# A change to a kernel

A Trainium2 kernel in raw Bass. Each change is traced through the code before it is run; then its result is given, and at the end why.

## The inputs

From the reference program:

~~~python
kernel_name = 'mk_conv_attn_hybrid_d2_conv_nchw128_a9adb0'
~~~

The reference program's inputs, by name, type and shape:

~~~text
x: float32 [2, 128, 48, 48]
L0_conv_Wx: float32 [128, 128]
L0_conv_bx: float32 [128]
L0_conv_Wp: float32 [128, 128]
L0_conv_bp: float32 [128]
L0_conv_f_conv_w: float32 [64, 4]
L0_conv_f_conv_b: float32 [64]
L0_conv_f_Wd: float32 [64, 64]
L0_conv_f_bd: float32 [64]
L0_conv_f_WB: float32 [64, 64]
L0_conv_f_WC: float32 [64, 64]
L0_conv_f_Alog: float32 [64, 64]
L0_conv_f_D: float32 [64]
L0_conv_r_conv_w: float32 [64, 4]
L0_conv_r_conv_b: float32 [64]
L0_conv_r_Wd: float32 [64, 64]
L0_conv_r_bd: float32 [64]
L0_conv_r_WB: float32 [64, 64]
L0_conv_r_WC: float32 [64, 64]
L0_conv_r_Alog: float32 [64, 64]
L0_conv_r_D: float32 [64]
L1_attn_w_qkv: float32 [128, 3072]
L1_attn_w_out: float32 [1024, 128]
L1_attn_b_out: float32 [128]
L1_ffn_router_w: float32 [128, 8]
L1_ffn_router_b: float32 [8]
L1_ffn_expert_w: float32 [8, 128, 128]
L1_ffn_expert_b: float32 [8, 128]
~~~

## The kernel

This version passes the check below. Parts that the changes do not touch are left out, as marked.

~~~python
from contextlib import ExitStack
import concourse.bass as bass
from concourse import mybir
ALU = mybir.AluOpType
ACT = mybir.ActivationFunctionType
AX = mybir.AxisListType
F32 = mybir.dt.float32
F16 = mybir.dt.float16
BF16 = mybir.dt.bfloat16
ds = bass.ds
P = 128
NB = 2
L = 48 * 48
NT = L // P
TT = NB * NT
# ... lines 16 to 19 left out
TAPS = 4
NG = 4
GS = NS // NG
# ... lines 23 to 25 left out
E = 8
SCALE = float(P) ** -0.5
BANK = 512
class Mem:
    def __init__(self, nc, ctx):
        self.nc, self.ctx = nc, ctx
    def sb(self, name, shape, dt=F32):
        return self.ctx.enter_context(self.nc.sbuf_tensor(name, shape, dt))
    def ps(self, name, shape, dt=F32):
        return self.ctx.enter_context(self.nc.psum_tensor(name, shape, dt))
    def sem(self, name):
        return self.ctx.enter_context(self.nc.semaphore(name))
def weight_phase(nc, m, s, dram, heads, others):
# ... lines 39 to 41 left out
    wps = m.ps("w_ps", [P, 4, 4, P])
# ... lines 43 to 54 left out
    with nc.Block() as block:
# ... lines 56 to 63 left out
        def _(v):
            count = 0
            def link(ins):
                nonlocal count
                count += 1
                ins.then_inc(step_in, 1)
                v.wait_ge(step_in, count)
            v.wait_ge(heads_loaded, 16 * len(heads))
            for k in range(3):
                for h in range(H):
                    last = nc.vector.tensor_scalar(dT[:, k, h, :], wqkvT[:, k, h, :], wqkvT[:, k, h, 0:1],
                                                   None, ALU.subtract)
# ... lines 76 to 78 left out
            qk = wps[:, 0:2].rearrange("p a r e -> p (a r) e")
            nc.vector.tensor_reduce(ext[:, 0, :], qk, AX.X, ALU.max)
            link(nc.vector.tensor_reduce(ext[:, 1, :], qk, AX.X, ALU.min))
            nc.vector.scalar_tensor_tensor(out=big[:], in0=ext[:, 1, :], scalar=-1.0, in1=ext[:, 0, :],
                                           op0=ALU.mult, op1=ALU.max).then_inc(big_in, 1)
            v.wait_ge(all_in, 1)
            link(nc.vector.tensor_scalar(allbig[:], allbig[:], 1e-30, None, ALU.max))
            link(nc.vector.reciprocal(inv[:], allbig[:]))
            nc.vector.tensor_scalar(escale[:], allbig[:], SCALE, None, ALU.mult)
            for h in range(H):
                last = nc.vector.tensor_scalar(mn[:, h, :], wps[:, h // 4, h % 4, :], inv[:, h:h + 1], None,
                                               ALU.mult)
            link(last)
            link(nc.vector.tensor_copy(m_hi[:], mn[:].rearrange("p h e -> p (h e)")))
            nc.vector.tensor_tensor(m_lo[:], mn[:].rearrange("p h e -> p (h e)"), m_hi[:], ALU.subtract)
            v.wait_ge(w_ps, 2)
            nc.vector.tensor_copy(vo[:, :, 0:P], wps[:, 2:4].rearrange("p a r e -> p (a r) e"))
            nc.vector.memset(vo[0:1, :, P:P + 1], 1.0)
            nc.vector.tensor_copy(s["ident16"][:], s["ident"][:])
        @block.tensor
        def _(pe):
            pe.wait_ge(heads_loaded, 16 * len(heads))
            pe.wait_ge(d_in, 1)
            for h in range(H):
                mm = nc.tensor.matmul(wps[:, h // 4, h % 4, :], dT[:, 0, h, :], dT[:, 1, h, :],
                                      start=True, stop=True)
            mm.then_inc(w_ps, 1)
            for h in range(H):
                mm = nc.tensor.matmul(wps[:, 2 + h // 4, h % 4, :], dT[:, 2, h, :], wo[:, h, :],
                                      start=True, stop=True)
            mm.then_inc(w_ps, 1)
        @block.gpsimd
        def _(pool):
            pool.wait_ge(big_in, 1)
            nc.gpsimd.partition_all_reduce(allbig[:], big[:], P, bass.bass_isa.ReduceOp.max).then_inc(all_in, 1)
def stem_phase(nc, m, s):
    xin, u, xt, delta, dx = s["xin"], s["u"], s["xt"], s["delta"], s["dx"]
    par, ident = s["par"], s["ident"]
    bx, cb, bd, dd = (par[:, k:k + 1] for k in (0, 1, 2, 3))
    taps = [par[:, 4 + k:5 + k] for k in range(TAPS)]
    xg = delta
    stats = m.sb("gn_stats", [P, NB, NC, 6])
    mv = m.sb("gn_mv", [P, NB, 2])
    moments = m.sb("gn_moments", [P, NB, 2])
    group = m.sb("gn_group", [P, NB, 2])
    gvar = m.sb("gn_var", [P, NB])
# ... lines 125 to 130 stand in the diff
    group_ps = m.sem("group_ready")
    var_in = m.sem("gvar_ready")
    std_in = m.sem("gstd_ready")
    xg_in = m.sem("xg_ready")
    u_ps = m.sem("u_ps_ready")
    u_in = m.sem("u_ready")
    v_in = m.sem("conv_ready")
    xt_in = m.sem("xt_ready")
    z_ps = m.sem("z_ps_ready")
    z_abs = m.sem("z_abs_ready")
    z_used = m.sem("z_ps_used")
    z_exp = m.sem("z_exp_ready")
    u1_in = m.sem("one_plus_exp_ready")
    ln_in = m.sem("ln_ready")
    delta_in = m.sem("delta_ready")
    const_in = m.sem("stem_const")
    with nc.Block() as block:
        @block.vector
        def _(v):
            count = 0
            def link(ins):
                nonlocal count
                count += 1
                ins.then_inc(dve, 1)
                v.wait_ge(dve, count)
# ... lines 156 to 161 left out
            link(last)
            for b in range(NB):
                last = nc.vector.bn_aggr(mv[:, b, :], stats[:, b, :, :])
            link(last)
            nc.vector.tensor_copy(moments[:, :, 0], mv[:, :, 0])
            link(nc.vector.tensor_tensor(moments[:, :, 1], mv[:, :, 0], mv[:, :, 0], ALU.mult))
            nc.vector.tensor_tensor(moments[:, :, 1], moments[:, :, 1], mv[:, :, 1],
                                    ALU.add).then_inc(stats_in, 1)
            v.wait_ge(group_ps, 1)
            link(nc.vector.tensor_copy(group[:], gps[:, 0:2 * NB].rearrange("p (b k) -> p b k", b=NB)))
            link(nc.vector.tensor_tensor(gvar[:], group[:, :, 0], group[:, :, 0], ALU.mult))
            nc.vector.tensor_tensor(gvar[:], group[:, :, 1], gvar[:], ALU.subtract).then_inc(var_in, 1)
            v.wait_ge(std_in, 1)
            link(nc.vector.reciprocal(rstd[:], gvar[:]))
            for b in range(NB):
                nc.vector.tensor_scalar(xg[:, b, :], xin[:, b, :], group[:, b, 0:1], rstd[:, b:b + 1],
                                        ALU.subtract, ALU.mult).then_inc(xg_in, 1)
            for b in range(NB):
                v.wait_ge(u_in, 2 * NC * (b + 1))
                link(nc.vector.tensor_scalar(xt[:, b, :], u[:, b, 0:L], taps[0], cb, ALU.mult, ALU.add))
                for k in range(1, TAPS):
                    ins = nc.vector.scalar_tensor_tensor(out=xt[:, b, :], in0=u[:, b, k:k + L], scalar=taps[k],
                                                         in1=xt[:, b, :], op0=ALU.mult, op1=ALU.add)
                    if k < TAPS - 1:
                        link(ins)
                ins.then_inc(v_in, 1)
            for b in range(NB):
                v.wait_ge(z_exp, b + 1)
                scr = s["scratch"][:, b, :]
                link(nc.vector.tensor_scalar(scr, dx[:, b, :], 1.0, None, ALU.add))
                nc.vector.scalar_tensor_tensor(out=dx[:, b, :], in0=scr, scalar=1.0, in1=dx[:, b, :],
                                               op0=ALU.subtract, op1=ALU.subtract).then_inc(u1_in, 1)
                v.wait_ge(u1_in, b + 1)
                link(nc.vector.tensor_tensor(delta[:, b, :], delta[:, b, :], dx[:, b, :], ALU.subtract))
            for b in range(NB):
                v.wait_ge(ln_in, b + 1)
                nc.vector.tensor_tensor(delta[:, b, :], delta[:, b, :], s["scratch"][:, b, :],
                                        ALU.add).then_inc(delta_in, 1)
            v.wait_ge(delta_in, NB)
# ... lines 201 to 206 stand in the diff
            for b in range(NB):
                pe.wait_ge(xg_in, b + 1)
                for c in range(NC):
                    k = b * NC + c
                    if k >= 4:
                        pe.wait_ge(u_in, 2 * (k - 3))
                    nc.tensor.matmul(proj[:, k % 4, 0:W], s["wxT"][:], xg[:, b, c * W:(c + 1) * W],
                                     start=True, stop=True).then_inc(u_ps, 1)
            for b in range(NB):
                pe.wait_ge(xt_in, b + 1)
                for c in range(NC):
                    k = b * NC + c
                    if k < 4:
                        pe.wait_ge(u_in, 2 * NB * NC)
                    else:
                        pe.wait_ge(z_used, k - 3)
                    nc.tensor.matmul(proj[:, k % 4, 0:W], s["wd"][:], xt[:, b, c * W:(c + 1) * W],
# ... lines 224 to 229 stand in the diff
            for b in range(NB):
                for c in range(NC):
                    k = b * NC + c
                    act.wait_ge(u_ps, k + 1)
                    lo = TAPS - 1 + c * W
                    nc.scalar.activation(u[0:D2, b, lo:lo + W], proj[0:D2, k % 4, 0:W], ACT.Identity,
                                         bias=bx[0:D2]).then_inc(u_in, 1)
                    hi = TAPS - 1 + L - 1 - c * W
                    nc.scalar.activation(u[D2:P, b, hi - W + 1:hi + 1][:, ::-1], proj[D2:P, k % 4, 0:W],
                                         ACT.Identity, bias=bx[D2:P]).then_inc(u_in, 1)
            def silu(b):
                act.wait_ge(v_in, b + 1)
                nc.scalar.activation(xt[:, b, :], xt[:, b, :], ACT.Silu).then_inc(xt_in, 1)
            def exp_abs(b):
                act.wait_ge(z_abs, NC * (b + 1))
                nc.scalar.activation(dx[:, b, :], dx[:, b, :], ACT.Exp, scale=-1.0).then_inc(z_exp, 1)
            silu(0)
            for b in range(NB):
                for c in range(NC):
                    k = b * NC + c
                    act.wait_ge(z_ps, k + 1)
                    cols = slice(c * W, (c + 1) * W)
# ... lines 252 to 261 left out
            nc.scalar.activation(s["alog"][:], s["alog"][:], ACT.Exp).then_inc(const_in, 1)
# ... lines 263 to 265 left out
        def _(pool):
            nc.gpsimd.tensor_scalar(s["dd"][:], ident[:], dd, None, ALU.mult)
            nc.gpsimd.tensor_copy(s["sel"][:], s["sel32"][:])
            for b in range(NB - 1):
                pool.wait_ge(delta_in, b + 1)
                nc.gpsimd.tensor_tensor(dx[:, b, :], delta[:, b, :], xt[:, b, :], ALU.mult)
def split_phase(nc, m, s, b):
    xt, parts = s["xt"], s["parts"]
    ps = m.ps(f"bc_ps{b}", [P, 4, 2, BANK])
    rest = m.sb(f"bc_rest{b}", [P, 4, 2, W])
    ps_ready = m.sem(f"bc_ps_ready{b}")
    first = m.sem(f"first_part{b}")
# ... lines 278 to 283 left out
    def out(g, c, rows):
        return parts[rows, g, c * W:(c + 2) * W].rearrange("p (j w) -> p j w", j=2)
    with nc.Block() as block:
        @block.tensor
        def _(pe):
            for k, (g, c) in enumerate(jobs):
                if k >= 4:
                    pe.wait_ge(rest_in, k - 3)
                for j in range(2):
                    mm = nc.tensor.matmul(ps[:, k % 4, j, 0:W], s["bcw"][:, g, :],
                                          xt[:, b, (c + j) * W:(c + j + 1) * W], start=True, stop=True)
                mm.then_inc(ps_ready, 1)
        @block.scalar
        def _(act):
            def take_second(k):
                act.wait_ge(rest_in, k + 1)
                nc.scalar.copy(out(*jobs[k], slice(D2, P)), rest[D2:P, k % 4]).then_inc(second, 1)
            for k, (g, c) in enumerate(jobs):
                act.wait_ge(ps_ready, k + 1)
                nc.scalar.copy(out(g, c, slice(0, P)), ps[:, k % 4, :, 0:W]).then_inc(first, 1)
# ... lines 304 to 306 left out
        def _(v):
            rows = slice(96, P)
            for k in range(len(jobs) + 2):
                if k < len(jobs):
                    v.wait_ge(first, k + 1)
# ... lines 312 to 316 left out
                    nc.vector.tensor_tensor(rest[D2:P, k % 4], ps[D2:P, k % 4, :, 0:W],
                                            out(*jobs[k], slice(D2, P)), ALU.subtract).then_inc(rest_in, 1)
                if k >= 1 and (k - 1) % 4 == 3:
                    v.wait_ge(rest_in, k)
                    nc.vector.tensor_copy(out(*jobs[k - 1], slice(D2, P)), rest[D2:P, 3]).then_inc(own_second, 1)
                if k >= 2 and (k - 2) % 4 == 3:
                    v.wait_ge(own_second, (k - 2) // 4 + 1)
                    nc.vector.tensor_tensor(out(*jobs[k - 2], rows), rest[rows, 3], out(*jobs[k - 2], rows),
                                            ALU.subtract).then_inc(own_third, 1)
        @block.gpsimd
        def _(pool):
            rows = slice(96, P)
            for i, k in enumerate(k for k in range(len(jobs)) if k % 4 != 3):
                pool.wait_ge(second, i + 1)
                nc.gpsimd.tensor_tensor(out(*jobs[k], rows), rest[rows, k % 4], out(*jobs[k], rows),
                                        ALU.subtract).then_inc(third, 1)
def scan_phase(nc, m, s, b):
    xt, delta, dx, u = s["xt"], s["delta"], s["dx"], s["u"]
    parts, sel, aneg, state = s["parts"], s["sel"], s["aneg"], s["state"]
    bps = m.ps(f"b_ps{b}", [P, 2, BANK])
    cps = m.ps(f"c_ps{b}", [P, 2, BANK])
    da = m.ps(f"da_ps{b}", [P, 2, BANK])
    yps = m.ps(f"y_ps{b}", [P, 2, BANK])
# ... lines 340 to 358 left out
    with nc.Block() as block:
        @block.tensor
        def _(pe):
            def broadcast(c, q, n, base, ps, used, ready):
# ... lines 363 to 374 left out
                for j in range(2):
                    mm = nc.tensor.matmul(ps[:, j, 0:W], lhs[j], rhs, start=True, stop=True)
                mm.then_inc(ready, 1)
# ... lines 378 to 383 left out
            def add(c, par, n, closes=False):
                pe.wait_ge(prod_ready, n + 1)
                for j in range(2):
                    mm = nc.tensor.matmul(yps[:, c % 2, 0:W], s["ident"][:], prod[:, par, j, :],
                                          start=False, stop=closes and j == 1)
                mm.then_inc(summed, 1)
            def step(c, q, buf, n):
                first = isinstance(q, int) and q == 0
# ... lines 392 to 394 left out
                if first:
                    if c >= 1:
                        add(c - 1, 1 - par, n - 1, closes=True)
# ... lines 398 to 401 left out
                else:
                    add(c, 1 - par, n - 1)
# ... lines 404 to 408 left out
            add(NC - 1, 1, last_pair, closes=True)
        @block.scalar
        def _(act):
            def take_y(c):
                act.wait_ge(summed, (c + 1) * NPAIR)
                lo, hi = TAPS - 1 + c * W, TAPS - 1 + L - 1 - c * W
                nc.scalar.copy(u[0:D2, b, lo:lo + W], yps[0:D2, c % 2, 0:W]).then_inc(y_taken, 1)
                nc.scalar.copy(u[D2:P, b, hi - W + 1:hi + 1][:, ::-1],
                               yps[D2:P, c % 2, 0:W]).then_inc(y_taken, 1)
            def step(c, q, buf, n):
                early = isinstance(n, int) and n < 1
                for j in range(2):
                    if not early:
                        act.wait_ge(scanned, 2 * n - 1 + j)
                    nc.scalar.activation(da[:, j, 0:W], delta[:, b, c * W:(c + 1) * W], ACT.Exp,
                                         scale=aneg[:, 2 * q + j:2 * q + j + 1] if isinstance(q, int)
                                         else aneg[:, ds(2 * q + j, 1)]).then_inc(da_ready, 1)
                    if j == 0:
# ... lines 427 to 429 left out
                        nc.scalar.copy(csb[:, buf], cps[:, :, 0:W]).then_inc(c_copied, 1)
# ... lines 431 to 435 left out
        def _(v):
            def times_b(c, par, n):
                v.wait_ge(b_ready, n + 1)
                dxc = dx[:, b, c * W:(c + 1) * W].rearrange("p (o w) -> p o w", o=1).broadcast_to([P, 2, W])
                nc.vector.tensor_tensor(dbx[:, par], bps[:, :, 0:W], dxc, ALU.mult).then_inc(dbx_ready, 1)
            def step(c, q, buf, n):
# ... lines 442 to 445 left out
                for j in range(2):
# ... lines 447 to 449 left out
                    nc.vector.tensor_tensor_scan(hh[:, buf, j, :], da[:, j, 0:W], dbx[:, par, j, :],
                                                 initial if c else 0.0, ALU.mult,
                                                 ALU.add).then_inc(scanned, 1)
# ... lines 453 to 459 left out
        def _(pool):
            def step(c, q, buf, n):
# ... lines 462 to 466 left out
                nc.gpsimd.tensor_tensor(prod[:, par], hh[:, buf], csb[:, buf], ALU.mult).then_inc(prod_ready, 1)
# ... lines 468 to 470 left out
def token_phase(nc, m, s):
    t, u, xin, ident = s["t"], s["u"], s["xin"], s["ident"]
    tok_hi, tok_lo, xT_hi, xT_lo = s["tok_hi"], s["tok_lo"], s["xT_hi"], s["xT_lo"]
    tps = m.ps("t_ps", [P, 4, 4, P])
    xps = m.ps("xh_ps", [P, 4, 4, P])
    stats = m.sb("ln1_stats", [P, TT, 6])
    mv = m.sb("ln1_mv", [P, TT, 2])
    std = m.sb("ln1_std", [P, TT])
    rstd = m.sb("ln1_rstd", [P, TT])
    shift = m.sb("ln1_shift", [P, TT])
    eps = m.sb("ln1_eps", [P, 1])
    xh = m.sb("xh", [P, TT, P])
# ... lines 483 to 495 left out
    NQ = TT // 4
    def row(lo):
        return s["rows"][:, lo:lo + P].rearrange("p (o c) -> p o c", o=1).broadcast_to([P, 4, P])
    def four(k):
        return slice(4 * k, 4 * k + 4)
    with nc.Block() as block:
        @block.tensor
        def _(pe):
            for k in range(NQ + 2):
                if k < NQ:
                    if k >= 4:
                        pe.wait_ge(t_in, k - 3)
                    for r in range(4):
                        b, i = divmod(4 * k + r, NT)
                        lo = TAPS - 1 + i * P
                        nc.tensor.matmul(tps[:, k % 4, r, :], u[:, b, lo:lo + P], s["wpT"][:],
                                         start=True, stop=False)
                        mm = nc.tensor.matmul(tps[:, k % 4, r, :], xin[:, b, i * P:(i + 1) * P], ident[:],
                                              start=False, stop=True)
                    mm.then_inc(t_ps, 1)
                if k >= 2:
# ... lines 517 to 521 left out
                    for r in range(4):
                        mm = nc.tensor.transpose(xps[:, j % 4, r, :], xh[:, 4 * j + r, :], ident[:])
                    mm.then_inc(x_ps, 1)
        @block.vector
        def _(v):
            nc.vector.memset(eps[:], 1e-5).then_inc(const_in, 1)
            nc.vector.memset(xh[:, :, 0], 1.0).then_inc(const_in, 1)
            for k in range(NQ + 3):
                if k < NQ:
                    v.wait_ge(t_ps, k + 1)
                    nc.vector.tensor_tensor(t[:, four(k), :], tps[:, k % 4], row(0), ALU.add).then_inc(t_in, 1)
                if 1 <= k <= NQ:
                    j = k - 1
                    v.wait_ge(std_in, j + 1)
                    nc.vector.reciprocal(rstd[:, four(j)], std[:, four(j)]).then_inc(rstd_in, 1)
                if k < NQ:
# ... lines 538 to 541 left out
                if 1 <= k <= NQ:
                    v.wait_ge(rstd_in, j + 1)
                    nc.vector.scalar_tensor_tensor(out=shift[:, four(j)], in0=mv[:, four(j), 0], scalar=-1.0,
                                                   in1=rstd[:, four(j)], op0=ALU.mult,
                                                   op1=ALU.mult).then_inc(shift_in, 1)
                if k < NQ:
                    v.wait_ge(st, k + 1)
                    for i in range(4 * k, 4 * k + 4):
                        last = nc.vector.bn_aggr(mv[:, i, :], stats[:, i, :])
                    last.then_inc(mv_in, 1)
                if k >= 3:
                    j = k - 3
                    v.wait_ge(xhi, j + 1)
                    cols = slice(4 * j * P, (4 * j + 4) * P)
                    nc.vector.tensor_tensor(xT_lo[:, cols], xps[:, j % 4].rearrange("p r t -> p (r t)"),
                                            xT_hi[:, cols], ALU.subtract).then_inc(xlo, 1)
        @block.scalar
        def _(act):
            act.wait_ge(const_in, 1)
            for k in range(NQ + 3):
                if k < NQ:
                    act.wait_ge(mv_in, k + 1)
                    nc.scalar.activation(std[:, four(k)], mv[:, four(k), 1], ACT.Sqrt,
                                         bias=eps[:]).then_inc(std_in, 1)
                if k >= 3:
                    j = k - 3
                    act.wait_ge(x_ps, j + 1)
                    nc.scalar.copy(xT_hi[:, 4 * j * P:(4 * j + 4) * P],
                                   xps[:, j % 4].rearrange("p r t -> p (r t)")).then_inc(xhi, 1)
                if 1 <= k <= NQ:
                    j = k - 1
                    act.wait_ge(shift_in, j + 1)
                    for i in range(4 * j, 4 * j + 4):
                        last = nc.scalar.activation(xh[:, i, 1:P], t[:, i, 1:P], ACT.Identity,
                                                    scale=rstd[:, i:i + 1], bias=shift[:, i:i + 1])
# ... lines 577 to 579 left out
                    nc.scalar.copy(tok_hi[:, four(j), :], xh[:, four(j), :]).then_inc(hi_in, 1)
        @block.gpsimd
        def _(pool):
            for k in range(NQ):
                pool.wait_ge(xh_in, k + 1)
                nc.gpsimd.tensor_tensor(t[:, four(k), :], t[:, four(k), :], row(P), ALU.add)
                pool.wait_ge(hi_in, k + 1)
                nc.gpsimd.tensor_tensor(tok_lo[:, four(k), :], xh[:, four(k), :], tok_hi[:, four(k), :],
                                        ALU.subtract)
def attention_phase(nc, m, s):
    t, xT_hi, xT_lo, tok_hi, tok_lo = s["t"], s["xT_hi"], s["xT_lo"], s["tok_hi"], s["tok_lo"]
    m_hi, m_lo, vo, escale, ident16 = s["m_hi"], s["m_lo"], s["vo"], s["escale"], s["ident16"]
    stats, mv = s["ln2_stats"], s["ln2_mv"]
# ... lines 593 to 595 left out
    TC = W // P
# ... lines 597 to 607 left out
    sps = m.ps("s_ps", [P, 2, 2, BANK])
    mps = m.ps("max_ps", [P, 2, BANK])
    pvps = m.ps("pv_ps", [P, BANK])
    misc = m.ps("misc_ps", [P, BANK])
# ... lines 612 to 646 left out
    def schedule(engine, body):
        def turn(G, half, proj=True, mx=True, row=True, main=True, prev=True):
            body(G, half, proj, mx, row, main, prev)
        def turns(first, end, **parts):
            if first < end:
                with engine.Fori(first // 2, end // 2) as k:
# ... lines 653 to 670 left out
    with nc.Block() as block:
        @block.tensor
        def _(pe):
# ... lines 674 to 696 left out
            def weighted_sum(kp, F, n):
# ... lines 698 to 701 left out
                for j in range(2):
                    keys = ds(k0 + (2 * kp + j) * P, P)
                    hi, lo = p_hi[:, kp % 3, j, :], p_lo[:, kp % 3, j, :]
                    nc.tensor.matmul(pvps[:, 0:W], tok_hi[:, keys], hi, start=kp + j == 0, stop=False)
                    nc.tensor.matmul(pvps[:, 0:W], tok_hi[:, keys], lo, start=False, stop=False)
                    mm = nc.tensor.matmul(pvps[:, 0:W], tok_lo[:, keys], hi, start=False,
                                          stop=kp == KP - 1 and j == 1)
                mm.then_inc(pv_done, 1)
            def output(F, par):
                pe.wait_ge(z_in, F + 1)
                w = ds(head(F) * OW, OW)
                for i in range(TC):
                    mm = nc.tensor.matmul(out_ps[:, i, :], z[:, par, i * P:(i + 1) * P], vo_flat[:, w],
                                          start=True, stop=True)
                mm.then_inc(o_ps, 1)
            def body(G, half, proj, mx, row, main, prev):
                F, M, R = G - LEAD, G - MLEAD, G - MLEAD - 1
                for kp in range(KP):
# ... lines 720 to 723 left out
                    if kp == 3 and row:
                        misc_free(G, "row", proj, row, prev)
                        pe.wait_ge(mneg_in, R + 1)
                        for i in range(TC):
                            mm = nc.tensor.matmul(misc[0:1, i * P:(i + 1) * P], mneg[:, 1 - half, i:i + 1],
                                                  ident16[:], start=True, stop=True)
                        mm.then_inc(row_ps, 1)
# ... lines 731 to 733 left out
                    if main:
# ... lines 735 to 740 left out
                        for j in range(2):
# ... lines 742 to 745 left out
                            mm = nc.tensor.matmul(o, xT_lo[:, keys], q_hi[:, q], start=False, stop=True)
                        mm.then_inc(s_ready, 1)
                    if mx:
# ... lines 749 to 752 left out
                        for j in range(2):
                            keys = ds(image(M) * L + (2 * (kp % 3) + j) * W, W)
                            mm = nc.tensor.matmul(mps[:, j, 0:W], q_hi[:, q], xT_hi[:, keys],
                                                  start=True, stop=True)
                        mm.then_inc(mx_ps, 1)
# ... lines 758 to 767 left out
        def _(act):
            def take_z(F, par):
                act.wait_ge(pv_done, (F + 1) * KP)
                wait(act, o_ps, F)
                nc.scalar.copy(z[:, par, :], pvps[:, 0:W]).then_inc(z_in, 1)
            def body(G, half, proj, mx, row, main, prev):
                F, R = G - LEAD, G - MLEAD - 1
                if main:
                    nc.scalar.copy(scale[:, half:half + 1], escale[:, ds(head(F), 1)]).then_inc(scale_in, 1)
                    act.wait_ge(scale_in, F + 1)
                for kp in range(KP):
                    if kp == 0 and proj:
                        act.wait_ge(q_ps, G + 1)
                        nc.scalar.copy(q_hi[:, ds(at(G), W)], misc[:, 0:W]).then_inc(qh_in, 1)
                    if kp == 2 and prev:
                        take_z(F - 1, 1 - half)
                    if kp == 3 and row:
                        act.wait_ge(row_ps, R + 1)
                        nc.scalar.copy(q_hi[0:1, ds(at(R), W)], misc[0:1, 0:W]).then_inc(row_in, 1)
                    if main:
# ... lines 788 to 792 left out
                        nc.scalar.activation(p_hi[:, kp % 3], src, ACT.Exp, scale=sc).then_inc(exp_hi, 1)
                        wait(act, lo_in, n - 2)
                        nc.scalar.activation(p32[:, kp % 3], src, ACT.Exp, scale=sc).then_inc(exp_in, 1)
# ... lines 796 to 798 left out
        def _(v):
            def add_output(F, par):
                v.wait_ge(o_ps, F + 1)
                nc.vector.reciprocal(rl[:, par, :], out_ps[:, :, P]).then_inc(rl_in, 1)
                v.wait_ge(rl_in, F + 1)
                for i in range(TC):
                    tok = t_flat[:, ds((tile(F) + i) * P, P)]
                    ins = nc.vector.scalar_tensor_tensor(out=tok, in0=out_ps[:, i, 0:P],
                                                         scalar=rl[:, par, i:i + 1], in1=tok,
                                                         op0=ALU.mult, op1=ALU.add)
                ins.then_inc(o_in, 1)
            def statistics(kp, last_turn):
                tiles = range(2 * kp, 2 * kp + 2)
                if last_turn:
                    tiles = range(NT + 2 * kp, NT + 2 * kp + 2)
                    if kp == 6:
                        v.wait_ge(o_in, NF - 1)
                        tiles = range(TT - 2 * TC, TT - TC)
                    elif kp > 6:
                        tiles = ()
# ... lines 819 to 822 left out
                for i in tiles:
                    nc.vector.bn_stats(stats[:, i, :], t[:, i, :]).then_inc(stats_in, 1)
            def body(G, half, proj, mx, row, main, prev):
                F, M, R = G - LEAD, G - MLEAD, G - MLEAD - 1
                if row:
                    v.wait_ge(mx_part, (R + 1) * KP)
                    nc.vector.tensor_reduce(mx_sb[:, 1 - half, :], mxp[:, 1 - half], AX.X,
                                            ALU.max).then_inc(mx_in, 1)
                    v.wait_ge(mx_in, R + 1)
                    nc.vector.tensor_scalar(mneg[:, 1 - half, :], mx_sb[:, 1 - half, :], -1.0, None,
                                            ALU.mult).then_inc(mneg_in, 1)
                for kp in range(KP):
                    n, nm = F * KP + kp, M * KP + kp
                    if mx:
                        v.wait_ge(mx_ps, nm + 1)
                        nc.vector.tensor_reduce(mxp[:, half, kp // 3, kp % 3:kp % 3 + 1], mps[:, :, 0:W],
                                                AX.XY, ALU.max).then_inc(mx_part, 1)
                    if kp == 0 and proj:
                        v.wait_ge(qh_in, G + 1)
                        cols = ds(at(G), W)
                        nc.vector.tensor_tensor(q_lo[:, cols], misc[:, 0:W], q_hi[:, cols],
                                                ALU.subtract).then_inc(ql_in, 1)
                    if kp == 5 and prev:
                        add_output(F - 1, 1 - half)
                    if main:
                        v.wait_ge(exp_in, n + 1)
                        wait(v, pv_done, n - 2)
                        nc.vector.tensor_tensor(p_lo[:, kp % 3], p32[:, kp % 3], p_hi[:, kp % 3],
                                                ALU.subtract).then_inc(lo_in, 1)
                    if isinstance(G, int) and G >= NF + MLEAD:
                        statistics(kp, G > NF + MLEAD)
            schedule(v, body)
            v.wait_ge(stats_in, TT - TC)
            for i in range(TT - TC):
                nc.vector.bn_aggr(mv[:, i, :], stats[:, i, :])
            add_output(NF - 1, 1)
def expert_phase(nc, m, s, out):
    t, ident = s["t"], s["ident"]
    stats, mv = s["ln2_stats"], s["ln2_mv"]
    std = m.sb("ln2_std", [P, TT])
    rstd = m.sb("ln2_rstd", [P, TT])
    eps = m.sb("ln2_eps", [P, 1])
    x2 = m.sb("x2", [P, TT, P])
    x2T = m.sb("x2T", [P, TT, P])
    lg = m.sb("logits", [P, TT, E])
    order = m.sb("order", [P, E])
    rest = m.sb("logits_rest", [P, TT, E])
    cand = m.sb("candidates", [P, TT, E])
    best = [m.sb(f"best{j}", [P, TT, E]) for j in range(2)]
    top = m.sb("top", [P, TT])
    first = m.sb("first", [P, TT])
# ... lines 874 to 884 stand in the diff
    std_in = m.sem("ln2_std_ready")
    x2_in = m.sem("x2_ready")
    a_ps = m.sem("a_ps_ready")
    a_used = m.sem("a_ps_used")
    r_ps = m.sem("router_ps_ready")
# ... lines 890 to 901 stand in the diff
            count = 0
            def link(ins):
                nonlocal count
                count += 1
# ... lines 906 to 911 stand in the diff
            for k in range(TT - W // P, TT):
                last = nc.vector.bn_aggr(mv[:, k, :], stats[:, k, :])
            last.then_inc(mv_in, 1)
# ... lines 915 to 954 stand in the diff
                        v.wait_ge(e_ps, k + 1 + e // 4)
                    for r in range(2):
                        if e:
                            v.wait_ge(e_used, k * E + 2 * e + r - 1)
                        nc.vector.scalar_tensor_tensor(
                            out=t[:, k + r, :], in0=eps_ps[:, r, e // 4, (e % 4) * P:(e % 4 + 1) * P],
                            scalar=wgt[:, k + r, e:e + 1], in1=t[:, k + r, :], op0=ALU.mult,
                            op1=ALU.add).then_inc(e_used, 1)
        @block.tensor
        def _(pe):
# ... lines 965 to 973 stand in the diff
                    pe.wait_ge(a_used, k - 1)
                for r in range(4):
                    mm = nc.tensor.transpose(aps[:, k % 2, r * P:(r + 1) * P], x2[:, 4 * k + r, :], ident[:])
# ... lines 977 to 983 stand in the diff
                        pe.wait_ge(e_used, (k - 2) * E + (j + 1) * E)
                    for r in range(2):
                        mm = nc.tensor.matmul(eps_ps[:, r, j, :], x2T[:, k + r, :],
                                              s["ew"][:, 4 * j:4 * j + 4, :].rearrange("p e c -> p (e c)"),
                                              start=True, stop=True)
# ... lines 989 to 1015 stand in the diff
            act.wait_ge(mv_in, 1)
            nc.scalar.activation(std[:], mv[:, :, 1], ACT.Sqrt, bias=eps[:]).then_inc(std_in, 1)
            for k in range(NQ):
# ... lines 1019 to 1029 stand in the diff
                nc.scalar.copy(ob[:, k % 2, :], aps[:, k % 2, :]).then_inc(a_used, 1)
        @block.sync
        def _(sp):
            for k in range(NQ):
                sp.wait_ge(a_used, NQ + k + 1)
                for b, lo, hi in SPANS[k]:
                    off = lo - 4 * k * P
                    sp.dma_start(out[b, :, lo - b * L:hi - b * L],
                                 ob[:, k % 2, off:off + hi - lo]).then_inc(stored[k % 2], 16)
            for k in (NQ - 2, NQ - 1):
                sp.wait_ge(stored[k % 2], 16 * SPL[k])
def spans(k):
    lo, hi = 4 * k * P, (4 * k + 4) * P
    return [(b, max(lo, b * L), min(hi, (b + 1) * L)) for b in range(NB)
            if max(lo, b * L) < min(hi, (b + 1) * L)]
SPANS = [spans(k) for k in range(TT // 4)]
SPL = [sum(len(x) for x in SPANS[k % 2:k + 1:2]) for k in range(TT // 4)]
def hybrid_kernel(nc, dram, out):
# ... lines 1048 to 1057 stand in the diff
        s["vo"] = m.sb("vo", [P, H, P + 1])
        s["escale"] = m.sb("escale", [P, H])
        s["ident16"] = m.sb("ident16", [P, P], F16)
        with ExitStack() as outer:
            mo = Mem(nc, outer)
            s["xin"] = mo.sb("xin", [P, NB, L])
            s["u"] = mo.sb("u", [P, NB, L + TAPS - 1])
            with ExitStack() as inner:
                mi = Mem(nc, inner)
                for name, shape in (("par", [P, 8]), ("alog", [P, NS]), ("aneg", [P, NS]), ("wxT", [P, P]),
                                    ("wd", [P, P]), ("dd", [P, P]), ("gavg", [P, P]),
                                    ("state", [P, NS]), ("bcw", [P, 2 * NG, P])):
                    s[name] = mi.sb(name, shape)
                s["sel"] = mi.sb("sel", [P, GS * P], BF16)
                for name in ("xt", "delta", "dx"):
                    s[name] = mi.sb(name, [P, NB, L])
                with ExitStack() as part:
                    mp = Mem(nc, part)
                    s["scratch"] = mp.sb("scratch", [P, NB, L])
                    s["sel32"] = mp.sb("sel32", [P, GS * P])
                    with ExitStack() as start:
                        mw = Mem(nc, start)
                        s["wqkvT"] = mw.sb("wqkvT", [P, 3, H, P])
# ... lines 1081 to 1087 stand in the diff
                    for b in range(NB):
                        with ExitStack() as one:
                            split_phase(nc, Mem(nc, one), s, b)
                        with ExitStack() as one:
                            scan_phase(nc, Mem(nc, one), s, b)
            raise_t = Mem(nc, outer)
            token_out(nc, raise_t, s, dram, out)
def token_out(nc, mo, s, dram, out):
    s["t"] = mo.sb("t", [P, TT, P])
    for name in ("tok_hi", "tok_lo"):
        s[name] = mo.sb(name, [P, TT, P], F16)
    for name in ("xT_hi", "xT_lo"):
        s[name] = mo.sb(name, [P, TT * P], F16)
    with ExitStack() as part:
        token_phase(nc, Mem(nc, part), s)
    s["ln2_stats"] = mo.sb("ln2_stats", [P, TT, 6])
    s["ln2_mv"] = mo.sb("ln2_mv", [P, TT, 2])
    with ExitStack() as part:
        attention_phase(nc, Mem(nc, part), s)
    with ExitStack() as part:
        expert_phase(nc, Mem(nc, part), s, out)
def _layout(i):
    import numpy as np
    g = {k: np.asarray(v) for k, v in i.items()}
    two = lambda name: [g[f"L0_conv_{d}_{name}"] for d in "fr"]
    f32 = np.float32
    par = np.zeros((P, 8), f32)
    par[:, 0] = g["L0_conv_bx"]
    for k, name in enumerate(("conv_b", "bd", "D")):
        par[:, 1 + k] = np.concatenate(two(name))
    par[:, 4:8] = np.concatenate(two("conv_w"))
    wd = np.zeros((P, P), f32)
    bcw = np.zeros((P, 2 * NG, P), f32)
    for d, w in enumerate(two("Wd")):
        wd[d * D2:(d + 1) * D2, d * D2:(d + 1) * D2] = w
    for which, name in enumerate(("WB", "WC")):
        for d, w in enumerate(two(name)):
            for k in range(NG):
                for row in (0, 64, 96):
                    lo = row + d * GS
                    bcw[d * D2:(d + 1) * D2, which * NG + k, lo:lo + GS] = w[:, k * GS:(k + 1) * GS]
    sel = np.zeros((P, GS, P), f32)
    for i_ in range(GS):
        for d in range(2):
            for row in (0, 64, 96):
                sel[row + d * GS + i_, i_, d * D2:(d + 1) * D2] = 1.0
# ... lines 1134 to 1140 stand in the diff
        "alog": np.concatenate(two("Alog")), "bcw": bcw, "sel32": sel.reshape(P, GS * P), "gavg": gavg,
# ... lines 1142 to 1148 stand in the diff
    from concourse import bacc
    from concourse.bass_utils import run_bass_kernel_spmd
    nc = bacc.Bacc("TRN2", target_bir_lowering=False, num_devices=1)
    arrays = {f"in_{k}": np.ascontiguousarray(v) for k, v in _layout(inputs).items()}
    dram = {k[3:]: nc.dram_tensor(k, a.shape, mybir.dt.from_np(a.dtype), kind="ExternalInput").ap()
            for k, a in arrays.items()}
    out = nc.dram_tensor("out", (NB, P, L), F32, kind="ExternalOutput").ap()
    hybrid_kernel(nc, dram, out)
    r = run_bass_kernel_spmd(nc, [arrays], core_ids=[0])
    return r.results[0]["out"].reshape(NB, P, 48, 48)
~~~

## The check

Each version is built for the chip and then run in the instruction-level simulator with its race detector on. The run must end, and the outputs must be finite and agree with the reference within bounds. A version can fail by a data race, a semaphore race, a deadlock, NaN or inf, wrong values, a read of memory that it has not written, or a refusal by the build. The simulator fills memory that was never written with NaN and refuses most reads of bytes that still belong to an earlier tile.

## Change 1, to the kernel above

~~~diff
--- before.py
+++ after.py
@@ -125,6 +125,9 @@
     rstd = m.sb("gn_rstd", [P, NB])
     eps = m.sb("gn_eps", [P, 1])
     gps = m.ps("gn_ps", [P, BANK])
+    fps = m.ps("fold_ps", [P, 3, BANK])
+    fold_ps = m.sem("fold_ps_ready")
+    folded = m.sem("folded")
     proj = m.ps("proj_ps", [P, 4, BANK])
     dve = m.sem("stem_dve")
     stats_in = m.sem("moments_ready")
@@ -201,6 +204,10 @@
             nc.vector.tensor_tensor(dx[:, NB - 1, :], delta[:, NB - 1, :], xt[:, NB - 1, :], ALU.mult)
         @block.tensor
         def _(pe):
+            ew = s["ew"][:].rearrange("p e c -> p (e c)")
+            for j in range(2):
+                nc.tensor.matmul(fps[:, j, :], s["fold"][:], ew[:, j * BANK:(j + 1) * BANK], start=True, stop=True)
+            nc.tensor.matmul(fps[:, 2, 0:E], s["fold"][:], s["rw"][:], start=True, stop=True).then_inc(fold_ps, 1)
             pe.wait_ge(stats_in, 1)
             nc.tensor.matmul(gps[:, 0:2 * NB], s["gavg"][:], moments[:].rearrange("p b k -> p (b k)"),
                              start=True, stop=True).then_inc(group_ps, 1)
@@ -224,6 +231,13 @@
                                      start=True, stop=True).then_inc(z_ps, 1)
         @block.scalar
         def _(act):
+            act.wait_ge(fold_ps, 1)
+            nc.scalar.copy(s["ew"][:].rearrange("p e c -> p (e c)"),
+                           fps[:, 0:2, :].rearrange("p j c -> p (j c)")).then_inc(folded, 1)
+            nc.scalar.copy(s["rw"][:], fps[:, 2, 0:E]).then_inc(folded, 1)
+            act.wait_ge(folded, 2)
+            nc.scalar.copy(s["ew"][0:1].rearrange("p e c -> p (e c)"), s["biases"][:, 0:E * P])
+            nc.scalar.copy(s["rw"][0:1, :], s["biases"][:, E * P:E * P + E])
             act.wait_ge(const_in, 1)
             act.wait_ge(var_in, 1)
             nc.scalar.activation(gvar[:], gvar[:], ACT.Sqrt, bias=eps[:]).then_inc(std_in, 1)
@@ -874,11 +888,9 @@
     ex = m.sb("router_exp", [P, TT, E])
     den = m.sb("top_sum", [P, TT])
     wgt = m.sb("weight", [P, TT, E])
-    wT = m.sb("weightT", [E, TT * P])
     ob = m.sb("out_sb", [P, 2, 4 * P])
     aps = m.ps("a_ps", [P, 2, BANK])
-    wps = m.ps("weightT_ps", [E, BANK])
-    rps = m.ps("router_ps", [P, BANK])
+    rps = m.ps("router_ps", [P, 2, BANK])
     eps_ps = m.ps("expert_ps", [P, 2, 2, BANK])
     dve = m.sem("expert_dve")
     mv_in = m.sem("ln2_mv_ready")
@@ -890,12 +902,12 @@
     sub_in = m.sem("less_top_ready")
     ex_in = m.sem("router_exp_ready")
     w_in = m.sem("weight_ready")
-    wT_ps = m.sem("weightT_ps_ready")
-    wT_in = m.sem("weightT_ready")
     e_ps = m.sem("expert_ps_ready")
     e_used = m.sem("expert_added")
     stored = [m.sem(f"stored{j}") for j in range(2)]
     NQ = TT // 4
+    CUT = 5
+    PARTS = ((0, 4 * CUT), (4 * CUT, TT))
     with nc.Block() as block:
         @block.vector
         def _(v):
@@ -906,6 +918,7 @@
                 ins.then_inc(dve, 1)
                 v.wait_ge(dve, count)
             nc.vector.memset(eps[:], 1e-5)
+            nc.vector.memset(x2[:, :, 0], 1.0)
             for k in range(TT - W // P, TT):
                 last = nc.vector.bn_stats(stats[:, k, :], t[:, k, :])
             link(last)
@@ -915,40 +928,41 @@
             v.wait_ge(std_in, 1)
             link(nc.vector.reciprocal(rstd[:], std[:]))
             for k in range(TT):
-                ins = nc.vector.tensor_scalar(x2[:, k, :], t[:, k, :], mv[:, k, 0:1], rstd[:, k:k + 1],
+                ins = nc.vector.tensor_scalar(x2[:, k, 1:P], t[:, k, 1:P], mv[:, k, 0:1], rstd[:, k:k + 1],
                                               ALU.subtract, ALU.mult)
                 if k % 4 == 3:
                     ins.then_inc(x2_in, 1)
             for e in range(E):
                 last = nc.vector.memset(order[:, e:e + 1], float(E - e))
             link(last)
-            rows = [P, TT, E]
-            v.wait_ge(r_ps, 1)
-            rb = s["rows"][:, 2 * P:2 * P + E].rearrange("p (o c) -> p o c", o=1).broadcast_to(rows)
-            link(nc.vector.tensor_tensor(lg[:], rps[:, 0:TT * E].rearrange("p (t e) -> p t e", t=TT), rb,
-                                         ALU.add))
-            orderb = order[:].rearrange("p (o c) -> p o c", o=1).broadcast_to(rows)
-            topb, firstb = (x[:].rearrange("p (t o) -> p t o", o=1).broadcast_to(rows) for x in (top, first))
-            def find_best(logits, j):
-                link(nc.vector.tensor_reduce(top[:], logits[:], AX.X, ALU.max))
-                if j == 0:
-                    nc.vector.tensor_tensor(ex[:], lg[:], topb, ALU.subtract).then_inc(sub_in, 1)
-                link(nc.vector.tensor_tensor(cand[:], logits[:], topb, ALU.is_equal))
-                link(nc.vector.tensor_tensor(cand[:], cand[:], orderb, ALU.mult))
-                link(nc.vector.tensor_reduce(first[:], cand[:], AX.X, ALU.max))
-                link(nc.vector.tensor_tensor(best[j][:], cand[:], firstb, ALU.is_equal))
-            find_best(lg, 0)
-            link(nc.vector.scalar_tensor_tensor(out=rest[:], in0=best[0][:], scalar=-3e38, in1=lg[:],
-                                                op0=ALU.mult, op1=ALU.add))
-            find_best(rest, 1)
-            link(nc.vector.tensor_tensor(cand[:], best[0][:], best[1][:], ALU.add))
-            v.wait_ge(ex_in, 1)
-            link(nc.vector.tensor_tensor(ex[:], ex[:], cand[:], ALU.mult))
-            link(nc.vector.tensor_reduce(den[:], ex[:], AX.X, ALU.add))
-            link(nc.vector.reciprocal(den[:], den[:]))
-            denb = den[:].rearrange("p (t o) -> p t o", o=1).broadcast_to(rows)
-            nc.vector.tensor_tensor(wgt[:], ex[:], denb, ALU.mult).then_inc(w_in, 1)
-            v.wait_ge(w_in, 1)
+            for g, (lo, hi) in enumerate(PARTS):
+                tiles = slice(lo, hi)
+                rows = [P, hi - lo, E]
+                v.wait_ge(r_ps, g + 1)
+                link(nc.vector.tensor_copy(lg[:, tiles], rps[:, g, lo * E:hi * E].rearrange("p (t e) -> p t e", e=E)))
+                orderb = order[:].rearrange("p (o c) -> p o c", o=1).broadcast_to(rows)
+                topb, firstb, denb = (x[:, tiles].rearrange("p (t o) -> p t o", o=1).broadcast_to(rows)
+                                      for x in (top, first, den))
+                exg, candg = ex[:, tiles], cand[:, tiles]
+                def find_best(logits, j):
+                    link(nc.vector.tensor_reduce(top[:, tiles], logits[:, tiles], AX.X, ALU.max))
+                    if j == 0:
+                        nc.vector.tensor_tensor(exg, lg[:, tiles], topb, ALU.subtract).then_inc(sub_in, 1)
+                    link(nc.vector.tensor_tensor(candg, logits[:, tiles], topb, ALU.is_equal))
+                    link(nc.vector.tensor_tensor(candg, candg, orderb, ALU.mult))
+                    link(nc.vector.tensor_reduce(first[:, tiles], candg, AX.X, ALU.max))
+                    link(nc.vector.tensor_tensor(best[j][:, tiles], candg, firstb, ALU.is_equal))
+                find_best(lg, 0)
+                link(nc.vector.scalar_tensor_tensor(out=rest[:, tiles], in0=best[0][:, tiles], scalar=-3e38,
+                                                    in1=lg[:, tiles], op0=ALU.mult, op1=ALU.add))
+                find_best(rest, 1)
+                link(nc.vector.tensor_tensor(candg, best[0][:, tiles], best[1][:, tiles], ALU.add))
+                v.wait_ge(ex_in, g + 1)
+                link(nc.vector.tensor_tensor(exg, exg, candg, ALU.mult))
+                link(nc.vector.tensor_reduce(den[:, tiles], exg, AX.X, ALU.add))
+                link(nc.vector.reciprocal(den[:, tiles], den[:, tiles]))
+                nc.vector.tensor_tensor(wgt[:, tiles], exg, denb, ALU.mult).then_inc(w_in, 1)
+            v.wait_ge(w_in, len(PARTS))
             for k in range(0, TT, 2):
                 for e in range(E):
                     if e % 4 == 0:
@@ -965,9 +979,10 @@
             def route(g):
                 pe.wait_ge(a_used, g + 1)
                 for k in range(4 * g, 4 * g + 4):
-                    mm = nc.tensor.matmul(rps[:, k * E:(k + 1) * E], x2T[:, k, :], s["rw"][:], start=True,
+                    mm = nc.tensor.matmul(rps[:, int(g >= CUT), k * E:(k + 1) * E], x2T[:, k, :], s["rw"][:], start=True,
                                           stop=True)
-                return mm
+                if g in (CUT - 1, NQ - 1):
+                    mm.then_inc(r_ps, 1)
             for k in range(NQ):
                 pe.wait_ge(x2_in, k + 1)
                 if k >= 2:
@@ -977,7 +992,7 @@
                 mm.then_inc(a_ps, 1)
                 if k >= 1:
                     route(k - 1)
-            route(NQ - 1).then_inc(r_ps, 1)
+            route(NQ - 1)
             def experts(k):
                 for j in range(2):
                     if k >= 2:
@@ -989,27 +1004,15 @@
                     mm.then_inc(e_ps, 1)
             def result(k):
                 pe.wait_ge(a_used, NQ + max(k - 1, 0))
-                pe.wait_ge(wT_in, k + 1)
                 pe.wait_ge(e_used, (4 * k + 4) * E)
                 for r in range(4):
                     i = 4 * k + r
-                    o = aps[:, k % 2, r * P:(r + 1) * P]
-                    nc.tensor.matmul(o, t[:, i, :], ident[:], start=True, stop=False)
-                    mm = nc.tensor.matmul(o, s["eb"][:], wT[:, i * P:(i + 1) * P], start=False, stop=True)
+                    mm = nc.tensor.transpose(aps[:, k % 2, r * P:(r + 1) * P], t[:, i, :], ident[:])
                 mm.then_inc(a_ps, 1)
-            experts(0)
-            pe.wait_ge(w_in, 1)
-            for k in range(2, TT, 2):
+            for k in range(0, TT, 2):
                 experts(k)
-                if k % 4 == 0:
+                if k % 4 == 0 and k:
                     result(k // 4 - 1)
-                else:
-                    g = k // 4
-                    if g:
-                        pe.wait_ge(wT_in, g)
-                    for r in range(4):
-                        mm = nc.tensor.transpose(wps[:, r * P:(r + 1) * P], wgt[:, 4 * g + r, :], ident[:])
-                    mm.then_inc(wT_ps, 1)
             result(NQ - 1)
         @block.scalar
         def _(act):
@@ -1019,11 +1022,12 @@
                 act.wait_ge(a_ps, k + 1)
                 nc.scalar.copy(x2T[:, 4 * k:4 * k + 4, :].rearrange("p r t -> p (r t)"),
                                aps[:, k % 2, :]).then_inc(a_used, 1)
-            act.wait_ge(sub_in, 1)
-            nc.scalar.activation(ex[:], ex[:], ACT.Exp).then_inc(ex_in, 1)
+                if k in (CUT + 1, NQ - 1):
+                    g = k // (NQ - 1)
+                    lo, hi = PARTS[g]
+                    act.wait_ge(sub_in, g + 1)
+                    nc.scalar.activation(ex[:, lo:hi], ex[:, lo:hi], ACT.Exp).then_inc(ex_in, 1)
             for k in range(NQ):
-                act.wait_ge(wT_ps, k + 1)
-                nc.scalar.copy(wT[:, 4 * k * P:(4 * k + 4) * P], wps[:]).then_inc(wT_in, 1)
                 act.wait_ge(a_ps, NQ + k + 1)
                 if k >= 2:
                     act.wait_ge(stored[k % 2], 16 * SPL[k - 2])
@@ -1048,10 +1052,11 @@
     with ExitStack() as ctx:
         m = Mem(nc, ctx)
         s = {"ident": m.sb("ident", [P, P]), "t": None}
-        s["rows"] = m.sb("rows", [P, 2 * P + E])
+        s["rows"] = m.sb("rows", [P, 2 * P])
         s["rw"] = m.sb("rw", [P, E])
         s["ew"] = m.sb("ew", [P, E, P])
-        s["eb"] = m.sb("eb", [E, P])
+        s["biases"] = m.sb("biases", [1, E * P + E])
+        s["fold"] = m.sb("fold", [P, P])
         s["wpT"] = m.sb("wpT", [P, P])
         s["m_hi"] = m.sb("m_hi", [P, H * P], F16)
         s["m_lo"] = m.sb("m_lo", [P, H * P], F16)
@@ -1081,7 +1086,7 @@
                         s["wo"] = mw.sb("wo", [P, H, P])
                         weight_phase(nc, mw, s, dram, ("wqkvT", "wo", "ident"),
                                      ("xin", "gavg", "wxT", "par", "wd", "alog", "sel32", "bcw", "wpT", "rows",
-                                      "rw", "ew", "eb"))
+                                      "rw", "ew", "biases", "fold"))
                     stem_phase(nc, mp, s)
                 with ExitStack() as part:
                     s["parts"] = Mem(nc, part).sb("parts", [P, 2 * NG, L], BF16)
@@ -1134,7 +1139,9 @@
     gavg = np.zeros((P, P), f32)
     for k in range(0, P, 4):
         gavg[k:k + 4, k:k + 4] = 0.25
-    rows = np.concatenate([g["L0_conv_bp"], g["L1_attn_b_out"], g["L1_ffn_router_b"]])
+    fold = np.eye(P, dtype=f32)
+    fold[0, :] = -1.0
+    rows = np.concatenate([g["L0_conv_bp"], g["L1_attn_b_out"]])
     return {
         "xin": g["x"].reshape(NB, P, L).transpose(1, 0, 2),
         "wxT": g["L0_conv_Wx"].T, "wpT": g["L0_conv_Wp"].T, "par": par, "wd": wd,
@@ -1142,7 +1149,8 @@
         "ident": np.eye(P, dtype=f32), "rows": np.broadcast_to(rows, (P, rows.size)),
         "wqkvT": g["L1_attn_w_qkv"].reshape(P, 3, H, P).transpose(3, 1, 2, 0),
         "wo": g["L1_attn_w_out"].reshape(H, P, P).transpose(1, 0, 2),
-        "rw": g["L1_ffn_router_w"], "ew": g["L1_ffn_expert_w"].transpose(1, 0, 2), "eb": g["L1_ffn_expert_b"],
+        "rw": g["L1_ffn_router_w"], "ew": g["L1_ffn_expert_w"].transpose(1, 0, 2),
+        "biases": np.concatenate([g["L1_ffn_expert_b"].reshape(-1), g["L1_ffn_router_b"]])[None], "fold": fold,
     }
 def kernel(**inputs):
     import numpy as np
~~~

### Trace

1. The diff, in order:
   - Stem gains `fps` (3 banks) and semaphores `fold_ps` and `folded`.
   - Stem TensorE gains three matmuls with `s["fold"]` over `ew` and `rw`.
   - Stem ScalarE copies `fps` over `ew` and `rw`, then overwrites row 0 from `biases`.
   - Expert phase drops `wT`, `wps`, `wT_ps` and `wT_in`; `rps` becomes 2 banks; `CUT = 5` and `PARTS` appear.
   - VectorE memsets `x2[:, :, 0]`, normalises columns 1:P, and runs routing once per part.
   - `route` picks a bank and increments `r_ps` at g = 4 and g = 8.
   - TensorE loses the weight transposes and the bias matmul; `result` becomes a transpose.
   - ScalarE runs Exp inside its copy loop at k = 6 and k = 8.
   - Tiles and layout: `rows` shrinks, `eb` goes, `biases` [1, 1032] and `fold` [128, 128] arrive.

2. PSUM space. Stem: `gps` 1 + `fps` 3 + `proj` 4 = 8 banks; `stem_phase` stands outside the `start` stack that holds `w_ps`. Expert: `aps` 2 + `rps` 2 + `eps_ps` 4 = 8. Both fit exactly. SBUF growth at the top is 4128 + 512 - 512 - 32 = 4096 bytes per partition, while the expert phase loses 18432 with `wT`. The full totals need omitted lines, so no sum is formed.

3. Are the fold operands present? `biases` and `fold` are in the `others` list of `weight_phase`, beside `ew` and `rw`. The loader and its count are left out; `wxT` and `par` are read in the stem without a wait of their own, so the arrival belongs to those lines.

4. Fold matmuls. `fps[:, j, :]` takes 512 fp32 columns, one bank, from `ew[:, j * BANK:(j + 1) * BANK]`; `fps[:, 2, 0:E]` takes 8. Each is a single group with start and stop. Only the third increments `fold_ps`. Does 1 cover the first two? The Trainium skill's TensorE page says MATMULs complete in program order, so yes. That also ends TensorE's reads of `ew` and `rw` before ScalarE overwrites them.

5. ScalarE: the source `fps[:, 0:2, :]` is 1024 contiguous fp32 values and the destination has 1024. TensorE moves on to `gps`, another bank, so nothing collides. The row-0 copies overwrite bytes of the two earlier copies; `act.wait_ge(folded, 2)` needs both increments, so the write-after-write is ordered. Sources `biases[:, 0:1024]` and `[:, 1024:1032]` lie on partition 0, like the destinations. Readers come only in `expert_phase`, several Blocks later.

6. Can the stem now stall? ScalarE first waits for `fold_ps`, which TensorE meets before its own `stats_in` wait. VectorE's `std_in` wait is only delayed. No cycle.

7. Values. Out row m is the sum over k of fold[k, m]·ew[k]. With `fold[0, :] = -1.0` on an identity, rows m ≥ 1 hold ew[m] - ew[0]; row 0 holds -ew[0] and is replaced by the bias. Normalised x2 has mean zero, so x0 = -(x1 + ... + x127), and x·ew equals the sum over m ≥ 1 of xm(ew[m] - ew[0]). With column 0 equal to 1, the bias adds exactly once. `biases` is flattened as e·P + c, matching `"p e c -> p (e c)"`. The expert bias is scaled by `wgt` along with the product, which replaces the old `eb` matmul. The residual reads `t`, whose column 0 is untouched. Rounding of the mean leaves errors around fp32 size; a near-tie flip in routing is improbable.

8. Writing x2: the memset precedes `link(last)` on VectorE, and `link` waits for a later instruction's increment. Transposes wait for `x2_in`. Columns 0 and 1:P are disjoint and together cover the tile, so no NaN enters.

9. Routing on TensorE. NQ = 9. At k = 1 route(0) waits a_used ≥ 1. At k = 5 route(4) writes tiles 16-19, columns 128:160 of bank 0, and raises `r_ps` to 1. Route(5) starts at column 160 of bank 1; route(8) ends at 288 and raises `r_ps` to 2. VectorE reads bank 0 columns 0:160 and bank 1 columns 160:288, exactly what was written. While VectorE reads bank 0, TensorE writes bank 1 or `aps`; the PSUM page's bank collision is avoided.

10. Does Exp inside the ScalarE loop lock up? At k = 6, ScalarE copies first (a_used = 7), then waits `sub_in` ≥ 1. VectorE issues all 36 x2 tiles with no wait between them and needs `r_ps` 1 from route(4), which needs a_used 5: met. TensorE at k = 7 needs a_used 6, and at k = 8 it needs 7: met. Route(7) needs a_used 8, which comes after the Exp; the Exp depends only on part 0. At k = 8, g = 8//8 = 1; ScalarE has a_used at 9 before waiting `sub_in` 2, so route(8) proceeds. VectorE reaches part 1 after `ex_in` 1, already given. No cycle.

11. Data between the parts. Exp on `ex[:, 0:20]` starts after the subtraction's increment, and the multiply waits `ex_in` g + 1. Part 1 touches tiles 20-35 only. Is the subtraction's unlinked read of `top` finished before the second `find_best` rewrites it? Several `link` waits on later VectorE instructions lie between, and that queue is strict FIFO. `wgt` of part 0 has no link, but `v.wait_ge(w_in, len(PARTS))` needs both increments before any expert sum.

12. Expert loop. With the weight transposes gone, does TensorE still need `w_in`? Of its remaining operands, `x2T`, `ew` and `ident` do not depend on it, and `t`, which VectorE updates after its own `w_in` wait, is read only behind `pe.wait_ge(e_used, (4 * k + 4) * E)`. Experts(0) writes `eps_ps`; experts(2) waits e_used 8 and 16. A middle trip k = 16 waits 120 and 128; the last, k = 34, waits 264 and 272. Pair k - 2 yields exactly those counts. VectorE's `e_ps` waits are met by two increments per pair.

13. Results. Loop trips 4, 8, ..., 32 call result(0) to result(7), and the tail calls result(8): nine, giving a_ps 10 to 18. Result(0) waits e_used 32, met after experts(2), which was issued earlier. Result(7) waits 256 with experts(32) issued. Result(8) waits 288 = 36·8. Bank reuse: results 0 and 1 need a_used 9; result(2) needs 10, the copy of result(0). The transpose of fp32 `t` into fp32 PSUM equals the former identity matmul. All waits on `wT_ps` and `wT_in` went away with their increments.

14. Other references: `rows` is read only at row(0) and row(P), within 256 columns, and the layout supplies 256. No printed reader of `eb` remains.

15. Weighing: no fault was found. The riskiest new access is ScalarE's in-place overwrite of `ew`, closed by `act.wait_ge(fold_ps, 1)`, and its row-0 rewrite, closed by `act.wait_ge(folded, 2)`. The interleaved Exp is the second risk, and step 10 closes it. What remains uncertain is the omitted loader and total space. The forecast is a pass.

Verdict before the run: it passes the check (chance of passing: 88 in 100).

### Result

The version passed the check.

## Why change 1 passed

A near version failed with a data race:

~~~text
PsumBankConflict: PSUM bank conflict (core 0): DVE READ(router_ps) and the earlier PE WRITE(router_ps) both use PSUM bank 2, partitions 0-31, and nothing orders them: the earlier instruction is PE instruction #15576 and engine DVE is only synchronized with PE instructions through #15568.
Prior Instruction I-15069 :  PE Matmult out=[dt.float32@router_ps_set+184:[[512, 128], [1, 8]]] in=[dt.float32@rw_set:[[8, 128], [1, 8]], dt.float32@x2T_set+2944:[[4608, 128], [1, 128]]] start_tensor_calc=True stop_tensor_calc=True tile_size=(128, 128) tile_position=(0, 0) 
[cut]
~~~

From that version to this one:

~~~diff
--- before.py
+++ after.py
@@ -891,5 +891,5 @@
     ob = m.sb("out_sb", [P, 2, 4 * P])
     aps = m.ps("a_ps", [P, 2, BANK])
-    rps = m.ps("router_ps", [P, BANK])
+    rps = m.ps("router_ps", [P, 2, BANK])
     eps_ps = m.ps("expert_ps", [P, 2, 2, BANK])
     dve = m.sem("expert_dve")
@@ -940,5 +940,5 @@
                 rows = [P, hi - lo, E]
                 v.wait_ge(r_ps, g + 1)
-                link(nc.vector.tensor_copy(lg[:, tiles], rps[:, lo * E:hi * E].rearrange("p (t e) -> p t e", e=E)))
+                link(nc.vector.tensor_copy(lg[:, tiles], rps[:, g, lo * E:hi * E].rearrange("p (t e) -> p t e", e=E)))
                 orderb = order[:].rearrange("p (o c) -> p o c", o=1).broadcast_to(rows)
                 topb, firstb, denb = (x[:, tiles].rearrange("p (t o) -> p t o", o=1).broadcast_to(rows)
@@ -980,5 +980,5 @@
                 pe.wait_ge(a_used, g + 1)
                 for k in range(4 * g, 4 * g + 4):
-                    mm = nc.tensor.matmul(rps[:, k * E:(k + 1) * E], x2T[:, k, :], s["rw"][:], start=True,
+                    mm = nc.tensor.matmul(rps[:, int(g >= CUT), k * E:(k + 1) * E], x2T[:, k, :], s["rw"][:], start=True,
                                           stop=True)
                 if g in (CUT - 1, NQ - 1):
~~~

The easiest place to break is the overlap of routing halves. VectorE's first read needs only `v.wait_ge(r_ps, g + 1)` with g = 0, raised after route(4). ScalarE does not stop for `sub_in` until after its k = 6 copy, so TensorE may already be in route(5). The line that keeps this legal is `rps[:, int(g >= CUT), k * E:(k + 1) * E]` over `[P, 2, BANK]`: route(5) writes the second bank while VectorE reads `rps[:, g, lo * E:hi * E]` in the first.

In the near version both halves share one bank. The message names a DVE read of `router_ps` and a PE write at offset 184 = 23·8, with `x2T` offset 2944 = 23·128. That is tile 23, the last of route(5). PE #15576 is eight past #15568, which fits four transposes and four matmuls after route(4). The columns are disjoint (0:160 against 184:192), so only the bank is shared. The PSUM page gives the rule: two engines on one bank and quadrant collide even at disjoint columns. Message and page agree.

The fold adds no fault: `act.wait_ge(fold_ps, 1)` holds back the overwrite of `ew` and `rw`, and `act.wait_ge(folded, 2)` holds back the row-0 rewrite.

On a chip. No chip run of this version is shown, and a pass in the simulator leaves that open.

The trace in hindsight. Step 9 decided it: it put route(4) at columns 128:160 of the first bank and route(5) at 160 of the second, and cited the bank rule rather than column overlap. Steps 10 to 13 recount correctly. Step 15 ranked the `ew` overwrite as riskiest, whereas the near version failed at the bank split. Step 3 and the space total in step 2 rested on left-out lines, and step 7's near-tie remark was a guess. The pass settles for this build that the tiles fit, that the loaded operands were present, and that the values stayed within the bounds on the inputs tested.

To carry over. When a change lets one engine read the first part of a PSUM result while TensorE still writes the next part, check that the parts lie in different banks (or quadrants), since disjoint columns of one bank still collide.
